# A change to a kernel

A Trainium2 kernel in raw Bass. Each change is traced through the code before it is run; then its result is given, and at the end why.

## The inputs

From the reference program:

~~~python
kernel_name = 'mk_conv_preact_d2_conv_nchw64_23bea6'
_drawn_inputs = setup_inputs
def setup_inputs(seed: int = 0):
    np.random.seed(seed)
    _w = jnp.asarray
    def _rec_inputs():
        import jax
        import jax.numpy as jnp
        _gk = jax.random.key(seed)
        x = -0.0003929 + 0.9999 * jax.random.normal(jax.random.fold_in(_gk, 1), (256, 64, 32, 32), jnp.float32)
        return x
    x = _rec_inputs()
    def _L0_conv_setup():
        import jax, jax.numpy as jnp
        import numpy as np
        B, T = (4, 64)
        HID = 64
        HT, WD = (32, 32)
        def log_g(x):
            return jnp.where(x >= 0, jnp.log(jnp.maximum(x, 0) + 0.5), -jax.nn.softplus(-x))
        key = jax.random.key(seed)
        k1, k2, k3 = jax.random.split(key, 3)
        x = jax.random.normal(k1, (B * T, HID, HT, WD), dtype=jnp.float32)
        conv_w = jax.random.normal(k2, (3 * HID, HID, 3, 3), dtype=jnp.float32) * 0.05
        conv_b = jax.random.normal(k3, (3 * HID,), dtype=jnp.float32) * 0.05
        h0 = jnp.zeros((B, HID, HT, WD), dtype=jnp.float32)
        return {'x': x, 'conv_w': conv_w, 'conv_b': conv_b, 'h0': h0}
    _L0_conv_all = _L0_conv_setup()
    _L0_conv_in = {k: v for k, v in _L0_conv_all.items() if k in ('conv_w', 'conv_b', 'h0', )}
    del _L0_conv_all
    def _L1_conv_setup():
        import jax, jax.numpy as jnp
        import numpy as np
        EPS = 0.001
        key = jax.random.key(seed)
        k1, k2 = jax.random.split(key)
        B, C, W, H = (16, 64, 256, 256)
        x = jax.random.normal(k1, (B, C, W, H), dtype=jnp.float32)
        keep = (jax.random.uniform(k2, (B, W, H)) < 0.3).astype(jnp.float32)
        x = x * keep[:, None, :, :]
        return {'x': x}
    _L1_conv_all = _L1_conv_setup()
    _L1_conv_in = {k: v for k, v in _L1_conv_all.items() if k in ()}
    del _L1_conv_all
    return {
        "x": x,
        "L0_conv_conv_w": _L0_conv_in["conv_w"],
        "L0_conv_conv_b": _L0_conv_in["conv_b"],
        "L0_conv_h0": _L0_conv_in["h0"],
    }
def setup_inputs(seed=0):
    import zlib
    import numpy as np
    out = dict(_drawn_inputs(seed))
    spreads = {'L0_conv_h0': (0.0, 0.8)}
    factors = {}
    for name, (base, spread) in spreads.items():
        noise = np.random.default_rng([zlib.crc32(name.encode()), seed]).standard_normal(out[name].shape)
        drawn = base * np.exp(spread * noise) if base else spread * noise
        out[name] = jnp.asarray(drawn.astype(out[name].dtype))
    for name, factor in factors.items():
        out[name] = (out[name] * factor).astype(out[name].dtype)
    return out
~~~

## The kernel

This version passes the check below. Parts that the changes do not touch are left out, as marked.

~~~python
import concourse.bass as bass
from concourse import mybir
from contextlib import ExitStack
SEQS, STEPS, CH, SIDE = 4, 64, 64, 32
PX = SIDE * SIDE
PAD = SIDE + 2
PP = PAD * PAD
HALF = PX // 2
ROWS = SIDE // 2
TAPS = 9
GROUPS = STEPS
TILES = 2
NT = GROUPS * TILES
XRING = 4
GN_EPS, BN_EPS = 1e-5, 1e-3
XSCALE = 512.0
WSCALE = 4096.0
COPIES = 8
PASSES = [(0, t, t) for t in range(9)] + [(1, t, t + 3) for t in range(3)] + [(1, t, t) for t in range(6, 9)]
K_S1, K_S2, K_MEAN, K_RSTD, K_FIRST, K_COUNT, K_END = 0, 2, 4, 6, 8, 10, 11
C_IDENT, C_PAIR, C_FOLD, C_SPREAD, C_OWN, C_ALL, C_ROW, C_SUM, C_FIRST, C_END = (
    0, 128, 256, 384, 896, 1152, 1664, 1792, 1824, 1825)
# ... lines 23 to 30 left out
        for image in range(2):
# ... lines 32 to 38 left out
    for image in range(2):
# ... lines 40 to 42 left out
    def __init__(self, i, plus, times=4):
        self.i, self.plus, self.times = i, plus, times
    def __add__(self, n):
        return At(self.i, self.plus + n, self.times)
    def exists(self):
        return self.i is not None or 0 <= self.plus < GROUPS
    def value(self, each, more=0):
        known = each * self.plus + more
        return known if self.i is None else self.i * (each * self.times) + known
    def round(self, ring, each, more=0):
        known = each * (self.plus // ring) + more
        return known if self.i is None else self.i * (each * (self.times // ring)) + known
    def done(self, each):
        return self.value(each, each) if self.i is not None else each * min(self.plus + 1, GROUPS)
    def slot(self, ring):
        return self.plus % ring
def wait(engine, semaphore, value):
    if not isinstance(value, int) or value > 0:
        engine.wait_ge(semaphore, value)
def preact_kernel(nc, x, conv_w, conv_b, h0, table, out, x1_dram, mask_dram):
    f32, f16, bf16, i32 = mybir.dt.float32, mybir.dt.float16, mybir.dt.bfloat16, mybir.dt.int32
    ALU = mybir.AluOpType
    ACT = mybir.ActivationFunctionType
    AX = mybir.AxisListType.X
# ... lines 67 to 71 left out
    ctx = ExitStack()
    with ctx:
        def sb(name, shape, dt=f32):
            return ctx.enter_context(nc.sbuf_tensor(name, shape, dt))
        def sem(name):
            return ctx.enter_context(nc.semaphore(name))
        consts = sb("consts", [128, C_END])
        spread = sb("spread", [128, 4, 128], bf16)
        ident16 = sb("ident16", [128, 128], f16)
        wst = sb("wst", [128, 15, 128], f16)
        bias = sb("bias", [128, 1])
        bias_half = sb("bias_half", [128, 1])
        unscale = sb("unscale", [128, 1])
        X = sb("X", [128, XRING * TILES, PX])
        XN = sb("XN", [128, TILES, PX])
        XH = sb("XH", [128, TILES, PP], f16)
        XL = sb("XL", [128, TILES, PP], f16)
        U = sb("U", [128, 8, PP], f16)
        Z = sb("Z", [128, 8, PP], f16)
        F = sb("F", [128, TILES, PX])
        S = sb("S", [128, TILES, PX])
        Tc = sb("Tc", [128, TILES, PX])
        H = sb("H", [128, TILES, 2, PX])
        Y = sb("Y", [128, TILES, PX])
        MK = sb("MK", [128, 4, HALF], bf16)
        bn1 = sb("bn1", [128, TILES, 12])
        bn2 = sb("bn2", [128, TILES, 12])
        mv1 = sb("mv1", [128, TILES, 2])
        mv2 = sb("mv2", [128, TILES, 2])
        mg1 = sb("mg1", [128, TILES])
        dm1 = sb("dm1", [128, TILES])
        dm2 = sb("dm2", [128, TILES])
        ve1 = sb("ve1", [128, TILES])
        ve2 = sb("ve2", [128, TILES])
        pw1 = sb("pw1", [128, TILES])
        r1 = sb("r1", [128, TILES])
        power = sb("power", [128, TILES])
        xscale = sb("xscale", [128, TILES])
        idle = sb("idle", [128, 2])
        keep = sb("keep", [128, 4, K_END])
        kept = sb("kept", [128, GROUPS, K_END])
# ... lines 113 to 119 left out
        coef_b = sb("coef_b", [128, GROUPS, TILES])
        coef_c = sb("coef_c", [128, GROUPS, TILES])
        conv = ctx.enter_context(nc.psum_tensor("conv", [128, 2, PX], f32))
        bcast = ctx.enter_context(nc.psum_tensor("bcast", [128, PX], f32))
        sums = ctx.enter_context(nc.psum_tensor("sums", [128, HALF], f32))
        stat = ctx.enter_context(nc.psum_tensor("stat", [128, HALF], f32))
        names = """consts_in h0_in weights_in prep zeroed transposed split_ready setup_done h_init
            xn_ready xh_ready xl_ready conv_done evac_done g_ready fh_ready h_ready x1_ready
            bn1_done bn2_done st1_ready st2_ready avg1_done avg2_done link1 link2 ve1_ready ve2_ready pw1_done
            r1_ready r2_ready y_ready sums_done mask_ready bc_done ym_ready sq_done stored
            counts_ready counts_out fold folded pow_in pow_out coef_ready
            bc2_done t_done w_done first_fixed out_ready""".split()
        s = {n: sem(n) for n in names}
        loaded = [sem(f"loaded{n}") for n in range(XRING)]
        copied = [sem(f"copied{p}") for p in range(2)]
        mask_out = [sem(f"mask_out{p}") for p in range(2)]
        out_stored = [sem(f"out_stored{p}") for p in range(2)]
        back_in = [sem(f"back_in{n}") for n in range(XRING)]
        def wprep(p):
            return conv[:, 0, :].bitcast(f16)[:, 128 * p:128 * (p + 1)]
        def results(g):
            return (F, S)[g.slot(2)]
        def step_of(v, g):
            if g.i is None:
                return v[g.plus]
            return v[bass.ds(g.value(1), 1)].rearrange("a c p -> (a c) p")
        def images_of(v, g, image):
            v = v[image::2]
            if g.i is None:
                return v[:, g.plus].rearrange("k c p -> c k p")
            return v[:, bass.ds(g.value(1), 1)].rearrange("k a c p -> (a c) k p")
        def operand_slot(g, image, k):
            return 4 * g.slot(2) + 2 * image + k
        def kept_of(g, column=None, t=kept):
            cols = slice(None) if column is None else slice(column, column + 1)
            if g.i is None:
                return t[:, g.plus, cols]
            return t[:, bass.ds(g.value(1), 1), cols].rearrange("p a b -> p (a b)")
        def group_of_x(g):
            slot = TILES * g.slot(XRING)
            return X[:, slot:slot + TILES, :].rearrange("p k x -> p (k x)")
        def mask_rows(slot):
            return MK[0:128:16, slot, :]
        inner = lambda t, k: t[:, k, :].rearrange("p (a b) -> p a b", b=PAD)[:, 1:1 + SIDE, 1:1 + SIDE]
        square = lambda ap: ap.rearrange("p (a b) -> p a b", b=SIDE)
        rows_of = lambda image: slice(CH * image, CH * (image + 1))
        block = ctx.enter_context(nc.Block())
        @block.sync
        def _(sp):
            sp.dma_start(consts[:, :], table).then_inc(s["consts_in"], 16)
            def wait_all(*pairs):
                pairs = [(semaphore, v if isinstance(v, int) else sp.snap(sp.to_reg(v))) for semaphore, v in pairs]
                sp.wait_ge(s["consts_in"], 16)
                for semaphore, value in pairs:
                    wait(sp, semaphore, value)
# ... lines 175 to 181 left out
            def load(g):
                if not g.exists():
                    return
                wait_all((s["y_ready"], (g + -XRING).value(TILES, TILES)),
                         (s["stored"], (g + -XRING).value(16, 16)))
                slot = TILES * g.slot(XRING)
                for image in range(2):
                    sp.dma_start(X[rows_of(image), slot:slot + TILES, :], images_of(x_v, g, image))\
                        .then_inc(loaded[g.slot(XRING)], 16)
            def copies(g):
                if not g.exists():
                    return
                wait_all((s["xl_ready"], g.value(TILES, TILES)),
                         (s["conv_done"], (g + -2).value(4, 4)))
                done, n = copied[g.slot(2)], SIDE * PAD
                for image in range(2):
                    slot = operand_slot(g, image, 0)
                    both, of = slice(slot, slot + TILES), rows_of(image)
                    sp.dma_start(U[0:CH, both, :], XH[of, :, :]).then_inc(done, 16)
                    sp.dma_start(U[CH:128, both, :], XL[of, :, :]).then_inc(done, 16)
                    sp.dma_start(Z[0:CH, both, 0:n], XH[of, :, 0:n]).then_inc(done, 16)
                    sp.dma_start(Z[CH:128, both, 0:n], XH[of, :, PAD:PAD + n]).then_inc(done, 16)
            def store(g):
                if not g.exists():
                    return
                wait_all((s["x1_ready"], g.value(TILES, TILES)))
                sp.dma_start(step_of(x1_dram, g), group_of_x(g)).then_inc(s["stored"], 16)
            def store_mask(g):
                if not g.exists():
                    return
                wait_all((s["mask_ready"], g.value(1, 1)))
                sp.dma_start(step_of(mask_dram, g), mask_rows(g.slot(2))).then_inc(mask_out[g.slot(2)], 16)
            def step(g):
                copies(g + 1)
                store(g + -1)
                store_mask(g + -2)
                load(g + 3)
            load(At(None, 0))
            load(At(None, 1))
            for seq in range(SEQS):
                sp.dma_start(H[rows_of(seq % 2), seq // 2, 1, :], h0_v[seq]).then_inc(s["h0_in"], 16)
            wait(sp, s["setup_done"], 1)
            for n in range(-1, 4):
                step(At(None, n))
# ... lines 226 to 228 left out
            for n in range(60, GROUPS + 2):
                step(At(None, n))
            sp.wait_ge(s["stored"], 16 * GROUPS)
            for p in range(2):
                sp.wait_ge(mask_out[p], 16 * (GROUPS // 2))
            sp.wait_ge(s["y_ready"], NT)
            sp.wait_ge(s["bc_done"], NT)
            def fetch(g):
                if not g.exists():
                    return
                before = (g + -XRING).value(TILES, TILES)
                wait_all((s["t_done"], before), (s["w_done"], before), (s["bc2_done"], before))
                done = back_in[g.slot(XRING)]
                sp.dma_start(group_of_x(g), step_of(x1_dram, g)).then_inc(done, 16)
                sp.dma_start(mask_rows(g.slot(XRING)), step_of(mask_dram, g)).then_inc(done, 16)
            def put(g):
                if not g.exists():
                    return
                wait_all((s["out_ready"], g.value(TILES, TILES)))
                for image in range(2):
                    sp.dma_start(images_of(out_v, g, image), results(g)[rows_of(image), :, :])\
                        .then_inc(out_stored[g.slot(2)], 16)
# ... lines 251 to 262 left out
            for p in range(2):
                sp.wait_ge(out_stored[p], 32 * (GROUPS // 2))
        @block.tensor
        def _(pe):
            mm = nc.tensor.matmul
            pe.wait_ge(s["split_ready"], 1)
            split = XN[:, 0, :].bitcast(f16)
            for p, (low, first_tap, next_tap) in enumerate(PASSES):
                part = split[:, low * 1024:low * 1024 + CH * TAPS].rearrange("p (c t) -> p t c", t=TAPS)
                for n, tap in enumerate((first_tap, next_tap)):
                    last = nc.tensor.transpose(wprep(p)[CH * n:CH * (n + 1), :], part[:, tap, :], ident16[:, :])
            last.then_inc(s["transposed"], 1)
            pe.wait_ge(s["setup_done"], 1)
            def unit(g, k, image):
                if not g.exists():
                    return
                if image == 0:
                    wait(pe, copied[g.slot(2)], g.round(2, 16 * COPIES, 16 * COPIES))
                wait(pe, s["evac_done"], g.value(4, 2 * k + image - 1))
                slot = operand_slot(g, image, k)
                for p, (low, tap, _) in enumerate(PASSES):
                    operand = Z if 9 <= p < 12 else U
                    ky, kx = divmod(tap, 3)
                    padded = operand[:, slot, :].rearrange("p (a b) -> p a b", b=PAD)
                    for h in range(2):
                        at = h * ROWS + ky
                        last = mm(conv[:, image, h * HALF:(h + 1) * HALF], wst[:, p, :],
                                  padded[:, at:at + ROWS, kx:kx + SIDE], start=(p == 0), stop=(p == len(PASSES) - 1))
                last.then_inc(s["conv_done"], 1)
            def average(g, mv, ready, to, done, read1, read2):
                if not g.exists():
                    return
                wait(pe, s[ready], g.done(1))
                wait(pe, s["ve1_ready"], read1)
                wait(pe, s["ve2_ready"], read2)
                mm(stat[:, to:to + 4], consts[:, C_PAIR:C_PAIR + 128], mv[:, :, :].rearrange("p k m -> p (k m)"),
                   start=True, stop=True).then_inc(s[done], 1)
            def channel_sums(g):
                if not g.exists():
                    return
                wait(pe, s["y_ready"], g.value(TILES, TILES))
                wait(pe, s["mask_ready"], g.value(1, 0))
                for chunk in range(4):
                    k, h = divmod(chunk, 2)
                    last = mm(sums[32 * chunk:32 * chunk + 32, :], consts[:, C_SUM:C_SUM + 32],
                              Y[:, k, h * HALF:(h + 1) * HALF], start=True, stop=True)
                last.then_inc(s["sums_done"], 1)
            def spread_mask(g, k):
                if not g.exists():
                    return
                wait(pe, s["mask_ready"], g.value(1, 1))
                wait(pe, s["ym_ready"], g.value(TILES, k))
                for h in range(2):
                    last = mm(bcast[:, h * HALF:(h + 1) * HALF], spread[:, 2 * k + h, :], MK[:, g.slot(2), :],
                              start=True, stop=True)
                last.then_inc(s["bc_done"], 1)
            def step(g):
                unit(g, 0, 0)
                channel_sums(g + -2)
                unit(g, 0, 1)
                average(g + -1, mv2, "st2_ready", 4, "avg2_done", (g + 1).done(1), (g + -2).done(1))
                spread_mask(g + -2, 0)
                unit(g, 1, 0)
                average(g + 2, mv1, "st1_ready", 0, "avg1_done", (g + 1).done(1), (g + -1).done(1))
                spread_mask(g + -2, 1)
                unit(g, 1, 1)
            for n in range(-2, 4):
                step(At(None, n))
# ... lines 331 to 361 left out
        def _(act):
            def high(g, k):
                if not g.exists():
                    return
                wait(act, s["xn_ready"], g.value(TILES, k + 1))
                before = g + -1
                wait(act, copied[before.slot(2)], before.round(2, 16 * COPIES, 16 * COPIES))
                nc.scalar.activation(inner(XH, k), square(XN[:, k, :]), ACT.Copy).then_inc(s["xh_ready"], 1)
            def gates(g, k, image):
                if not g.exists():
                    return
                wait(act, s["conv_done"], g.value(4, 2 * k + image + 1))
                wait(act, s["h_ready"], g.value(TILES, k - TILES + 1))
                to, a, b = rows_of(image), slice(0, CH), slice(CH, 128)
                nc.scalar.activation(F[to, k, :], conv[a, image, :], ACT.Sigmoid, bias=bias[a, :], scale=unscale[a, :])
                nc.scalar.activation(S[to, k, :], conv[b, image, :], ACT.Sigmoid, bias=bias[b, :], scale=unscale[b, :])
                nc.scalar.activation(Tc[to, k, :], conv[b, image, :], ACT.Identity, bias=bias_half[b, :],
                                     scale=unscale[b, :]).then_inc(s["evac_done"], 1)
            def squares(g, k):
                if not g.exists():
                    return
                wait(act, s["ym_ready"], g.value(TILES, k + 1))
                nc.scalar.activation(Y[:, k, :], Y[:, k, :], ACT.Square, accum_out=keep[:, g.slot(4), K_S2 + k:K_S2 + k + 1])\
                    .then_inc(s["sq_done"], 1)
            def step(g):
                gates(g + -1, 1, 1)
                high(g + 1, 0)
                high(g + 1, 1)
                gates(g, 0, 0)
                gates(g, 0, 1)
                squares(g + -2, 0)
                gates(g, 1, 0)
                squares(g + -2, 1)
            act.wait_ge(s["h0_in"], 64)
            for k in range(TILES):
                nc.scalar.activation(H[:, k, 0, :], H[:, k, 1, :], ACT.Sigmoid).then_inc(s["h_init"], 1)
# ... lines 398 to 400 left out
            with act.Fori(0, 14) as i:
                for q in range(4):
                    step(At(i, 4 + q))
            for n in range(60, GROUPS + 2):
                step(At(None, n))
            act.wait_ge(s["coef_ready"], 1)
            def affine(g):
                for k in range(TILES):
                    slot = TILES * g.slot(XRING) + k
                    if k == 0:
                        wait(act, back_in[g.slot(XRING)], g.round(XRING, 32, 32))
                        wait(act, out_stored[g.slot(2)], (g + -2).round(2, 32, 32))
                    nc.scalar.activation(results(g)[:, k, :], X[:, slot, :], ACT.Identity,
                                         scale=kept_of(g, k, coef_a), bias=kept_of(g, k, coef_b))\
                        .then_inc(s["w_done"], 1)
# ... lines 416 to 422 left out
        @block.gpsimd
        def _(pool):
            nc.gpsimd.memset(power[:, :], -0.5)
            nc.gpsimd.memset(xscale[:, :], XSCALE)
            nc.gpsimd.memset(XH[:, :, :], 0.0)
            nc.gpsimd.memset(XL[:, :, :], 0.0)
            nc.gpsimd.memset(MK[:, :, :], 0.0).then_inc(s["zeroed"], 1)
            pool.wait_ge(s["zeroed"], 1)
            def low(g, k):
                if not g.exists():
                    return
                wait(pool, s["xh_ready"], g.value(TILES, k + 1))
                before = g + -1
                wait(pool, copied[before.slot(2)], before.round(2, 16 * COPIES, 16 * COPIES))
                nc.gpsimd.tensor_tensor(inner(XL, k), square(XN[:, k, :]), inner(XH, k), ALU.subtract)\
                    .then_inc(s["xl_ready"], 1)
            def add_h(g, k):
                if not g.exists():
                    return
                wait(pool, s["h_ready"], g.value(TILES, k + 1))
                at = X[:, TILES * g.slot(XRING) + k, :]
                nc.gpsimd.tensor_tensor(at, at, H[:, k, g.slot(2), :], ALU.add).then_inc(s["x1_ready"], 1)
            def rstd1(g):
                if not g.exists():
                    return
                wait(pool, s["ve1_ready"], g.value(1, 1))
                nc.gpsimd.tensor_tensor(pw1[:, :], ve1[:, :], power[:, :], ALU.pow).then_inc(s["pw1_done"], 1)
                wait(pool, s["pw1_done"], g.value(1, 1))
                nc.gpsimd.tensor_tensor(r1[:, :], pw1[:, :], xscale[:, :], ALU.mult)\
                    .then_inc(s["r1_ready"], 1)
            def rstd2(g):
                if not g.exists():
                    return
                wait(pool, s["ve2_ready"], g.value(1, 1))
                nc.gpsimd.tensor_tensor(keep[:, g.slot(4), K_RSTD:K_RSTD + TILES], ve2[:, :], power[:, :], ALU.pow).then_inc(s["r2_ready"], 1)
            def step(g):
                low(g + 1, 0)
                low(g + 1, 1)
                add_h(g + -1, 1)
                rstd2(g + -1)
                add_h(g, 0)
                rstd1(g + 2)
            for n in range(-2, 4):
                step(At(None, n))
            with pool.Fori(0, 14) as i:
                for q in range(4):
                    step(At(i, 4 + q))
            for n in range(60, GROUPS + 1):
                step(At(None, n))
            pool.wait_ge(s["pow_in"], 1)
            nc.gpsimd.tensor_tensor(end[:, 9:10], end[:, 8:9], power[:, 0:1], ALU.pow)\
                .then_inc(s["pow_out"], 1)
        @block.vector
        def _(dve):
            v = nc.vector
            prepared = [0]
            def then(ins):
                prepared[0] += 1
                ins.then_inc(s["prep"], 1)
                dve.wait_ge(s["prep"], prepared[0])
# ... lines 483 to 513 left out
            def stats1(g):
                if not g.exists():
                    return
                dve.wait_ge(loaded[g.slot(XRING)], g.round(XRING, 32, 32))
                for k in range(TILES):
                    at = X[:, TILES * g.slot(XRING) + k, :]
                    v.bn_stats(bn1[:, k, 0:6], at[:, 0:HALF])
                    v.bn_stats(bn1[:, k, 6:12], at[:, HALF:PX]).then_inc(s["bn1_done"], 1)
                wait(dve, s["bn1_done"], g.value(TILES, TILES))
                v.tensor_copy(idle[:, 0:1], idle[:, 1:2])
                for k in range(TILES):
                    last = v.bn_aggr(mv1[:, k, :], bn1[:, k, :])
                last.then_inc(s["st1_ready"], 1)
            def stats2(g):
                if not g.exists():
                    return
                for k in range(TILES):
                    wait(dve, s["x1_ready"], g.value(TILES, k + 1))
                    at = X[:, TILES * g.slot(XRING) + k, :]
                    v.bn_stats(bn2[:, k, 0:6], at[:, 0:HALF])
                    v.bn_stats(bn2[:, k, 6:12], at[:, HALF:PX]).then_inc(s["bn2_done"], 1)
                wait(dve, s["bn2_done"], g.value(TILES, TILES))
                v.tensor_copy(idle[:, 0:1], idle[:, 1:2])
                for k in range(TILES):
                    last = v.bn_aggr(mv2[:, k, :], bn2[:, k, :])
                last.then_inc(s["st2_ready"], 1)
            def finish(g, at, mv, mean, dm, ve, averaged, link, ready):
                wait(dve, s[averaged], g.done(1))
                pair = stat[:, at:at + 4].rearrange("p (k m) -> p m k", m=2)
                v.tensor_copy(mean, pair[:, 0, :])
                v.tensor_tensor(dm[:, :], mv[:, :, 0], pair[:, 0, :], ALU.subtract).then_inc(s[link], 1)
                wait(dve, s[link], g.value(2, 1))
                v.tensor_tensor(dm[:, :], dm[:, :], dm[:, :], ALU.mult).then_inc(s[link], 1)
                wait(dve, s[link], g.value(2, 2))
                v.scalar_tensor_tensor(ve[:, :], dm[:, :], GN_EPS, pair[:, 1, :], ALU.add, ALU.add)\
                    .then_inc(s[ready], 1)
            def finish1(g):
                if not g.exists():
                    return
                wait(dve, s["r1_ready"], g.value(1, 0))
                finish(g, 0, mv1, mg1[:, :], dm1, ve1, "avg1_done", "link1", "ve1_ready")
            def finish2(g):
                if not g.exists():
                    return
                wait(dve, s["r2_ready"], g.value(1, 0))
                finish(g, 4, mv2, keep[:, g.slot(4), K_MEAN:K_MEAN + TILES], dm2, ve2, "avg2_done", "link2", "ve2_ready")
            def normalise1(g, k):
                if not g.exists():
                    return
                wait(dve, s["r1_ready"], g.done(1))
                wait(dve, s["xl_ready"], g.value(TILES, k - TILES + 1))
                v.tensor_scalar(XN[:, k, :], X[:, TILES * g.slot(XRING) + k, :], mg1[:, k:k + 1], r1[:, k:k + 1],
                                ALU.subtract, ALU.mult).then_inc(s["xn_ready"], 1)
            def recur(g, k):
                if not g.exists():
                    return
                wait(dve, s["evac_done"], g.value(4, 2 * k + 2))
                wait(dve, s["x1_ready"], g.value(TILES, k - 2 * TILES + 1))
                f, c, i = F[:, k, :], Tc[:, k, :], S[:, k, :]
                v.tensor_tensor(c, c, i, ALU.max).then_inc(s["g_ready"], 1)
                wait(dve, s["g_ready"], g.value(TILES, k + 1))
                v.scalar_tensor_tensor(i, f, 1.0, c, ALU.subtract, ALU.mult)
                v.tensor_tensor(f, f, H[:, k, (g + 1).slot(2), :], ALU.mult).then_inc(s["fh_ready"], 1)
                wait(dve, s["fh_ready"], g.value(TILES, k + 1))
                v.tensor_tensor(H[:, k, g.slot(2), :], f, i, ALU.subtract).then_inc(s["h_ready"], 1)
            def mask(g):
                if not g.exists():
                    return
                wait(dve, s["sums_done"], g.done(1))
                wait(dve, mask_out[g.slot(2)], (g + -2).round(2, 16, 16))
                v.tensor_scalar(MK[:, g.slot(2), :], sums[:, :], 0.0, None, ALU.not_equal, ALU.add,
                                accum_out=keep[:, g.slot(4), K_COUNT:K_COUNT + 1]).then_inc(s["mask_ready"], 1)
            def masked(g, k):
                if not g.exists():
                    return
                wait(dve, s["bc_done"], g.value(TILES, k + 1))
                v.scalar_tensor_tensor(Y[:, k, :], bcast[:, :], 1.0, Y[:, k, :], ALU.mult, ALU.mult,
                                       accum_out=keep[:, g.slot(4), K_S1 + k:K_S1 + k + 1]).then_inc(s["ym_ready"], 1)
            def store_kept(g):
                if not g.exists():
                    return
                wait(dve, s["sq_done"], g.done(TILES))
                wait(dve, s["ym_ready"], g.done(TILES))
                v.tensor_copy(kept_of(g), keep[:, g.slot(4), :])
            def normalise2(g):
                if not g.exists():
                    return
                wait(dve, s["r2_ready"], g.done(1))
                for k in range(TILES):
                    wait(dve, s["sq_done"], g.value(TILES, k - TILES + 1))
                    mean, rstd = (keep[:, g.slot(4), c + k:c + k + 1] for c in (K_MEAN, K_RSTD))
                    v.tensor_scalar(Y[:, k, :], X[:, TILES * g.slot(XRING) + k, :], mean, rstd,
                                    ALU.subtract, ALU.mult).then_inc(s["y_ready"], 1)
                wait(dve, s["y_ready"], g.done(TILES))
                v.tensor_copy(keep[:, g.slot(4), K_FIRST:K_FIRST + TILES], Y[:, :, 0])
            def step(g):
                normalise1(g + 1, 0)
                normalise1(g + 1, 1)
                recur(g + -1, 1)
                mask(g + -2)
                stats1(g + 2)
                stats2(g + -1)
                masked(g + -2, 0)
                finish2(g + -1)
                recur(g, 0)
                masked(g + -2, 1)
                store_kept(g + -3)
                finish1(g + 2)
                normalise2(g + -1)
            for n in range(-2, 4):
                step(At(None, n))
            with dve.Fori(0, 14) as i:
                for q in range(4):
                    step(At(i, 4 + q))
            for n in range(60, GROUPS + 3):
                step(At(None, n))
            v.tensor_copy(end[:, 0:1], kept[:, 0, 0:1]).then_inc(s["counts_ready"], 1)
            dve.wait_ge(s["counts_out"], 1)
# ... lines 632 to 688 left out
def kernel(**inputs):
# ... lines 690 to 697 left out
    for name, a in arrays.items():
        args.append(nc.dram_tensor(name, a.shape, mybir.dt.from_np(a.dtype), kind="ExternalInput").ap())
    out = nc.dram_tensor("out_dram", (SEQS * STEPS, CH, SIDE, SIDE), mybir.dt.float32, kind="ExternalOutput").ap()
    x1 = nc.dram_tensor("x1_dram", (GROUPS, 128, TILES * PX), mybir.dt.float32, kind="Internal").ap()
    masks = nc.dram_tensor("mask_dram", (GROUPS, 8, HALF), mybir.dt.bfloat16, kind="Internal").ap()
# ... lines 703 to 706 left out
~~~

## The check

Each version is built for the chip and then run in the instruction-level simulator with its race detector on. The run must end, and the outputs must be finite and agree with the reference within bounds. A version can fail by a data race, a semaphore race, a deadlock, NaN or inf, wrong values, a read of memory that it has not written, or a refusal by the build. The simulator fills memory that was never written with NaN and refuses most reads of bytes that still belong to an earlier tile. The race detector takes semaphore waits and drains, with what follows from them, as order. Queue order serves between TensorE's matmuls and transposes, except in the row-tile case below; on another engine it does not order a compute instruction's write after an earlier compute instruction's read, whatever the distance. It also counts as data races, when nothing orders them, two engines on one PSUM bank and 32-partition quadrant, reads included; two matmuls from different row tiles of one tiling mode into one bank and quadrant; and two Pool instructions in which different Q7 cores both read or both write the same 16 partitions, the cores being counted from each operand's start partition. A wait on an engine's compute instruction covers its earlier compute instructions. Most reads of SBUF or PSUM bytes last written under another tensor's name are refused, padding included.

## Change 1, to the kernel above

~~~diff
--- before.py
+++ after.py
@@ -15,8 +15,9 @@
 GN_EPS, BN_EPS = 1e-5, 1e-3
 XSCALE = 512.0
 WSCALE = 4096.0
-COPIES = 8
-PASSES = [(0, t, t) for t in range(9)] + [(1, t, t + 3) for t in range(3)] + [(1, t, t) for t in range(6, 9)]
+COPIES = 12
+PASSES = ([("parts", 0, t, t) for t in range(9)] + [("rows", 1, t, t + 3) for t in range(3)]
+          + [("columns", 1, 6, 7), ("parts", 1, 8, 8)])
 K_S1, K_S2, K_MEAN, K_RSTD, K_FIRST, K_COUNT, K_END = 0, 2, 4, 6, 8, 10, 11
 C_IDENT, C_PAIR, C_FOLD, C_SPREAD, C_OWN, C_ALL, C_ROW, C_SUM, C_FIRST, C_END = (
     0, 128, 256, 384, 896, 1152, 1664, 1792, 1824, 1825)
@@ -78,7 +79,7 @@
         consts = sb("consts", [128, C_END])
         spread = sb("spread", [128, 4, 128], bf16)
         ident16 = sb("ident16", [128, 128], f16)
-        wst = sb("wst", [128, 15, 128], f16)
+        wst = sb("wst", [128, len(PASSES), 128], f16)
         bias = sb("bias", [128, 1])
         bias_half = sb("bias_half", [128, 1])
         unscale = sb("unscale", [128, 1])
@@ -87,26 +88,24 @@
         XH = sb("XH", [128, TILES, PP], f16)
         XL = sb("XL", [128, TILES, PP], f16)
         U = sb("U", [128, 8, PP], f16)
-        Z = sb("Z", [128, 8, PP], f16)
+        Z = sb("Z", [128, 8, SIDE * PAD], f16)
+        V = sb("V", [128, 8, SIDE * PAD], f16)
         F = sb("F", [128, TILES, PX])
         S = sb("S", [128, TILES, PX])
         Tc = sb("Tc", [128, TILES, PX])
         H = sb("H", [128, TILES, 2, PX])
-        Y = sb("Y", [128, TILES, PX])
+        Y = sb("Y", [128, 2 * TILES, PX])
+        MB = sb("MB", [128, 2, TILES, PX], bf16)
         MK = sb("MK", [128, 4, HALF], bf16)
         bn1 = sb("bn1", [128, TILES, 12])
         bn2 = sb("bn2", [128, TILES, 12])
-        mv1 = sb("mv1", [128, TILES, 2])
-        mv2 = sb("mv2", [128, TILES, 2])
-        mg1 = sb("mg1", [128, TILES])
-        dm1 = sb("dm1", [128, TILES])
-        dm2 = sb("dm2", [128, TILES])
-        ve1 = sb("ve1", [128, TILES])
-        ve2 = sb("ve2", [128, TILES])
-        pw1 = sb("pw1", [128, TILES])
-        r1 = sb("r1", [128, TILES])
-        power = sb("power", [128, TILES])
-        xscale = sb("xscale", [128, TILES])
+        mv = sb("mv", [128, 2 * TILES, 2])
+        dm = sb("dm", [128, 2 * TILES])
+        ve = sb("ve", [128, 2 * TILES])
+        pw = sb("pw", [128, 2 * TILES])
+        norm = sb("norm", [128, 2, 2 * TILES])
+        power = sb("power", [128, 2 * TILES])
+        scales = sb("scales", [128, 2 * TILES])
         idle = sb("idle", [128, 2])
         keep = sb("keep", [128, 4, K_END])
         kept = sb("kept", [128, GROUPS, K_END])
@@ -120,18 +119,18 @@
         coef_b = sb("coef_b", [128, GROUPS, TILES])
         coef_c = sb("coef_c", [128, GROUPS, TILES])
         conv = ctx.enter_context(nc.psum_tensor("conv", [128, 2, PX], f32))
-        bcast = ctx.enter_context(nc.psum_tensor("bcast", [128, PX], f32))
         sums = ctx.enter_context(nc.psum_tensor("sums", [128, HALF], f32))
         stat = ctx.enter_context(nc.psum_tensor("stat", [128, HALF], f32))
         names = """consts_in h0_in weights_in prep zeroed transposed split_ready setup_done h_init
             xn_ready xh_ready xl_ready conv_done evac_done g_ready fh_ready h_ready x1_ready
-            bn1_done bn2_done st1_ready st2_ready avg1_done avg2_done link1 link2 ve1_ready ve2_ready pw1_done
-            r1_ready r2_ready y_ready sums_done mask_ready bc_done ym_ready sq_done stored
+            bn1_done bn2_done pairs_ready pairs_done link ve_ready power_done
+            r_ready y_ready sums_done mask_ready ym_ready sq_done stored
             counts_ready counts_out fold folded pow_in pow_out coef_ready
             bc2_done t_done w_done first_fixed out_ready""".split()
         s = {n: sem(n) for n in names}
         loaded = [sem(f"loaded{n}") for n in range(XRING)]
         copied = [sem(f"copied{p}") for p in range(2)]
+        spread_in = [sem(f"spread_in{p}") for p in range(2)]
         mask_out = [sem(f"mask_out{p}") for p in range(2)]
         out_stored = [sem(f"out_stored{p}") for p in range(2)]
         back_in = [sem(f"back_in{n}") for n in range(XRING)]
@@ -193,7 +192,7 @@
                     return
                 wait_all((s["xl_ready"], g.value(TILES, TILES)),
                          (s["conv_done"], (g + -2).value(4, 4)))
-                done, n = copied[g.slot(2)], SIDE * PAD
+                done, n, used, below = copied[g.slot(2)], SIDE * PAD, SIDE * PAD - 2, 2 * PAD
                 for image in range(2):
                     slot = operand_slot(g, image, 0)
                     both, of = slice(slot, slot + TILES), rows_of(image)
@@ -201,6 +200,8 @@
                     sp.dma_start(U[CH:128, both, :], XL[of, :, :]).then_inc(done, 16)
                     sp.dma_start(Z[0:CH, both, 0:n], XH[of, :, 0:n]).then_inc(done, 16)
                     sp.dma_start(Z[CH:128, both, 0:n], XH[of, :, PAD:PAD + n]).then_inc(done, 16)
+                    sp.dma_start(V[0:CH, both, 0:used], XH[of, :, below:below + used]).then_inc(done, 16)
+                    sp.dma_start(V[CH:128, both, 0:used], XH[of, :, below + 1:below + 1 + used]).then_inc(done, 16)
             def store(g):
                 if not g.exists():
                     return
@@ -211,11 +212,23 @@
                     return
                 wait_all((s["mask_ready"], g.value(1, 1)))
                 sp.dma_start(step_of(mask_dram, g), mask_rows(g.slot(2))).then_inc(mask_out[g.slot(2)], 16)
+            def spread_mask(g):
+                if not g.exists():
+                    return
+                wait_all((mask_out[g.slot(2)], g.round(2, 16, 16)),
+                         (s["ym_ready"], (g + -2).value(TILES, TILES)))
+                rows = step_of(mask_dram, g).rearrange("(c i) x -> i c x", i=2)
+                for image in range(2):
+                    sp.dma_start(MB[rows_of(image), g.slot(2), :, :].rearrange("p k x -> p (k x)")
+                                 .rearrange("p (c x) -> p c x", x=HALF),
+                                 rows[image:image + 1].broadcast_to([CH, 2 * TILES, HALF]))\
+                        .then_inc(spread_in[g.slot(2)], 16)
             def step(g):
                 copies(g + 1)
+                store_mask(g + -2)
                 store(g + -1)
-                store_mask(g + -2)
                 load(g + 3)
+                spread_mask(g + -2)
             load(At(None, 0))
             load(At(None, 1))
             for seq in range(SEQS):
@@ -232,7 +245,6 @@
             for p in range(2):
                 sp.wait_ge(mask_out[p], 16 * (GROUPS // 2))
             sp.wait_ge(s["y_ready"], NT)
-            sp.wait_ge(s["bc_done"], NT)
             def fetch(g):
                 if not g.exists():
                     return
@@ -267,7 +279,7 @@
             mm = nc.tensor.matmul
             pe.wait_ge(s["split_ready"], 1)
             split = XN[:, 0, :].bitcast(f16)
-            for p, (low, first_tap, next_tap) in enumerate(PASSES):
+            for p, (_, low, first_tap, next_tap) in enumerate(PASSES):
                 part = split[:, low * 1024:low * 1024 + CH * TAPS].rearrange("p (c t) -> p t c", t=TAPS)
                 for n, tap in enumerate((first_tap, next_tap)):
                     last = nc.tensor.transpose(wprep(p)[CH * n:CH * (n + 1), :], part[:, tap, :], ident16[:, :])
@@ -280,23 +292,20 @@
                     wait(pe, copied[g.slot(2)], g.round(2, 16 * COPIES, 16 * COPIES))
                 wait(pe, s["evac_done"], g.value(4, 2 * k + image - 1))
                 slot = operand_slot(g, image, k)
-                for p, (low, tap, _) in enumerate(PASSES):
-                    operand = Z if 9 <= p < 12 else U
+                for p, (operand, _, tap, _) in enumerate(PASSES):
                     ky, kx = divmod(tap, 3)
-                    padded = operand[:, slot, :].rearrange("p (a b) -> p a b", b=PAD)
+                    first_row = ky - 2 if operand == "columns" else ky
+                    padded = dict(parts=U, rows=Z, columns=V)[operand][:, slot, :].rearrange("p (a b) -> p a b", b=PAD)
                     for h in range(2):
-                        at = h * ROWS + ky
+                        at = h * ROWS + first_row
                         last = mm(conv[:, image, h * HALF:(h + 1) * HALF], wst[:, p, :],
                                   padded[:, at:at + ROWS, kx:kx + SIDE], start=(p == 0), stop=(p == len(PASSES) - 1))
                 last.then_inc(s["conv_done"], 1)
-            def average(g, mv, ready, to, done, read1, read2):
-                if not g.exists():
-                    return
-                wait(pe, s[ready], g.done(1))
-                wait(pe, s["ve1_ready"], read1)
-                wait(pe, s["ve2_ready"], read2)
-                mm(stat[:, to:to + 4], consts[:, C_PAIR:C_PAIR + 128], mv[:, :, :].rearrange("p k m -> p (k m)"),
-                   start=True, stop=True).then_inc(s[done], 1)
+            def average(g):
+                wait(pe, s["pairs_ready"], g.value(1, 3))
+                wait(pe, s["ve_ready"], g.value(1, 2))
+                mm(stat[:, 0:4 * TILES], consts[:, C_PAIR:C_PAIR + 128], mv[:, :, :].rearrange("p k m -> p (k m)"),
+                   start=True, stop=True).then_inc(s["pairs_done"], 1)
             def channel_sums(g):
                 if not g.exists():
                     return
@@ -305,26 +314,14 @@
                 for chunk in range(4):
                     k, h = divmod(chunk, 2)
                     last = mm(sums[32 * chunk:32 * chunk + 32, :], consts[:, C_SUM:C_SUM + 32],
-                              Y[:, k, h * HALF:(h + 1) * HALF], start=True, stop=True)
+                              Y[:, TILES * g.slot(2) + k, h * HALF:(h + 1) * HALF], start=True, stop=True)
                 last.then_inc(s["sums_done"], 1)
-            def spread_mask(g, k):
-                if not g.exists():
-                    return
-                wait(pe, s["mask_ready"], g.value(1, 1))
-                wait(pe, s["ym_ready"], g.value(TILES, k))
-                for h in range(2):
-                    last = mm(bcast[:, h * HALF:(h + 1) * HALF], spread[:, 2 * k + h, :], MK[:, g.slot(2), :],
-                              start=True, stop=True)
-                last.then_inc(s["bc_done"], 1)
             def step(g):
                 unit(g, 0, 0)
                 channel_sums(g + -2)
                 unit(g, 0, 1)
-                average(g + -1, mv2, "st2_ready", 4, "avg2_done", (g + 1).done(1), (g + -2).done(1))
-                spread_mask(g + -2, 0)
+                average(g)
                 unit(g, 1, 0)
-                average(g + 2, mv1, "st1_ready", 0, "avg1_done", (g + 1).done(1), (g + -1).done(1))
-                spread_mask(g + -2, 1)
                 unit(g, 1, 1)
             for n in range(-2, 4):
                 step(At(None, n))
@@ -381,7 +378,8 @@
                 if not g.exists():
                     return
                 wait(act, s["ym_ready"], g.value(TILES, k + 1))
-                nc.scalar.activation(Y[:, k, :], Y[:, k, :], ACT.Square, accum_out=keep[:, g.slot(4), K_S2 + k:K_S2 + k + 1])\
+                at = Y[:, TILES * g.slot(2) + k, :]
+                nc.scalar.activation(at, at, ACT.Square, accum_out=keep[:, g.slot(4), K_S2 + k:K_S2 + k + 1])\
                     .then_inc(s["sq_done"], 1)
             def step(g):
                 gates(g + -1, 1, 1)
@@ -389,9 +387,9 @@
                 high(g + 1, 1)
                 gates(g, 0, 0)
                 gates(g, 0, 1)
-                squares(g + -2, 0)
+                squares(g + -3, 0)
                 gates(g, 1, 0)
-                squares(g + -2, 1)
+                squares(g + -3, 1)
             act.wait_ge(s["h0_in"], 64)
             for k in range(TILES):
                 nc.scalar.activation(H[:, k, 0, :], H[:, k, 1, :], ACT.Sigmoid).then_inc(s["h_init"], 1)
@@ -401,7 +399,7 @@
             with act.Fori(0, 14) as i:
                 for q in range(4):
                     step(At(i, 4 + q))
-            for n in range(60, GROUPS + 2):
+            for n in range(60, GROUPS + 3):
                 step(At(None, n))
             act.wait_ge(s["coef_ready"], 1)
             def affine(g):
@@ -423,7 +421,9 @@
         @block.gpsimd
         def _(pool):
             nc.gpsimd.memset(power[:, :], -0.5)
-            nc.gpsimd.memset(xscale[:, :], XSCALE)
+            nc.gpsimd.memset(scales[:, 0:TILES], XSCALE)
+            nc.gpsimd.memset(scales[:, TILES:2 * TILES], 1.0)
+            nc.gpsimd.memset(mv[:, :, :], 0.0)
             nc.gpsimd.memset(XH[:, :, :], 0.0)
             nc.gpsimd.memset(XL[:, :, :], 0.0)
             nc.gpsimd.memset(MK[:, :, :], 0.0).then_inc(s["zeroed"], 1)
@@ -442,26 +442,17 @@
                 wait(pool, s["h_ready"], g.value(TILES, k + 1))
                 at = X[:, TILES * g.slot(XRING) + k, :]
                 nc.gpsimd.tensor_tensor(at, at, H[:, k, g.slot(2), :], ALU.add).then_inc(s["x1_ready"], 1)
-            def rstd1(g):
-                if not g.exists():
-                    return
-                wait(pool, s["ve1_ready"], g.value(1, 1))
-                nc.gpsimd.tensor_tensor(pw1[:, :], ve1[:, :], power[:, :], ALU.pow).then_inc(s["pw1_done"], 1)
-                wait(pool, s["pw1_done"], g.value(1, 1))
-                nc.gpsimd.tensor_tensor(r1[:, :], pw1[:, :], xscale[:, :], ALU.mult)\
-                    .then_inc(s["r1_ready"], 1)
-            def rstd2(g):
-                if not g.exists():
-                    return
-                wait(pool, s["ve2_ready"], g.value(1, 1))
-                nc.gpsimd.tensor_tensor(keep[:, g.slot(4), K_RSTD:K_RSTD + TILES], ve2[:, :], power[:, :], ALU.pow).then_inc(s["r2_ready"], 1)
+            def rstd(g):
+                wait(pool, s["ve_ready"], g.value(1, 3))
+                nc.gpsimd.tensor_tensor(pw[:, :], ve[:, :], power[:, :], ALU.pow).then_inc(s["power_done"], 1)
+                wait(pool, s["power_done"], g.value(1, 3))
+                nc.gpsimd.tensor_tensor(norm[:, 1, :], pw[:, :], scales[:, :], ALU.mult).then_inc(s["r_ready"], 1)
             def step(g):
                 low(g + 1, 0)
                 low(g + 1, 1)
                 add_h(g + -1, 1)
-                rstd2(g + -1)
+                rstd(g)
                 add_h(g, 0)
-                rstd1(g + 2)
             for n in range(-2, 4):
                 step(At(None, n))
             with pool.Fori(0, 14) as i:
@@ -522,8 +513,7 @@
                 wait(dve, s["bn1_done"], g.value(TILES, TILES))
                 v.tensor_copy(idle[:, 0:1], idle[:, 1:2])
                 for k in range(TILES):
-                    last = v.bn_aggr(mv1[:, k, :], bn1[:, k, :])
-                last.then_inc(s["st1_ready"], 1)
+                    v.bn_aggr(mv[:, k, :], bn1[:, k, :])
             def stats2(g):
                 if not g.exists():
                     return
@@ -535,34 +525,28 @@
                 wait(dve, s["bn2_done"], g.value(TILES, TILES))
                 v.tensor_copy(idle[:, 0:1], idle[:, 1:2])
                 for k in range(TILES):
-                    last = v.bn_aggr(mv2[:, k, :], bn2[:, k, :])
-                last.then_inc(s["st2_ready"], 1)
-            def finish(g, at, mv, mean, dm, ve, averaged, link, ready):
-                wait(dve, s[averaged], g.done(1))
-                pair = stat[:, at:at + 4].rearrange("p (k m) -> p m k", m=2)
-                v.tensor_copy(mean, pair[:, 0, :])
-                v.tensor_tensor(dm[:, :], mv[:, :, 0], pair[:, 0, :], ALU.subtract).then_inc(s[link], 1)
-                wait(dve, s[link], g.value(2, 1))
-                v.tensor_tensor(dm[:, :], dm[:, :], dm[:, :], ALU.mult).then_inc(s[link], 1)
-                wait(dve, s[link], g.value(2, 2))
+                    v.bn_aggr(mv[:, TILES + k, :], bn2[:, k, :])
+            def statistics(g):
+                stats1(g + 2)
+                stats2(g + -1)
+                v.tensor_copy(idle[:, 0:1], idle[:, 1:2]).then_inc(s["pairs_ready"], 1)
+            def finish(g):
+                wait(dve, s["pairs_done"], g.value(1, 3))
+                wait(dve, s["r_ready"], g.value(1, 2))
+                pair = stat[:, 0:4 * TILES].rearrange("p (k m) -> p m k", m=2)
+                v.tensor_copy(norm[:, 0, :], pair[:, 0, :])
+                v.tensor_tensor(dm[:, :], mv[:, :, 0], pair[:, 0, :], ALU.subtract).then_inc(s["link"], 1)
+                wait(dve, s["link"], g.value(2, 5))
+                v.tensor_tensor(dm[:, :], dm[:, :], dm[:, :], ALU.mult).then_inc(s["link"], 1)
+                wait(dve, s["link"], g.value(2, 6))
                 v.scalar_tensor_tensor(ve[:, :], dm[:, :], GN_EPS, pair[:, 1, :], ALU.add, ALU.add)\
-                    .then_inc(s[ready], 1)
-            def finish1(g):
-                if not g.exists():
-                    return
-                wait(dve, s["r1_ready"], g.value(1, 0))
-                finish(g, 0, mv1, mg1[:, :], dm1, ve1, "avg1_done", "link1", "ve1_ready")
-            def finish2(g):
-                if not g.exists():
-                    return
-                wait(dve, s["r2_ready"], g.value(1, 0))
-                finish(g, 4, mv2, keep[:, g.slot(4), K_MEAN:K_MEAN + TILES], dm2, ve2, "avg2_done", "link2", "ve2_ready")
+                    .then_inc(s["ve_ready"], 1)
             def normalise1(g, k):
                 if not g.exists():
                     return
-                wait(dve, s["r1_ready"], g.done(1))
+                wait(dve, s["r_ready"], g.value(1, 1))
                 wait(dve, s["xl_ready"], g.value(TILES, k - TILES + 1))
-                v.tensor_scalar(XN[:, k, :], X[:, TILES * g.slot(XRING) + k, :], mg1[:, k:k + 1], r1[:, k:k + 1],
+                v.tensor_scalar(XN[:, k, :], X[:, TILES * g.slot(XRING) + k, :], norm[:, 0, k:k + 1], norm[:, 1, k:k + 1],
                                 ALU.subtract, ALU.mult).then_inc(s["xn_ready"], 1)
             def recur(g, k):
                 if not g.exists():
@@ -586,8 +570,9 @@
             def masked(g, k):
                 if not g.exists():
                     return
-                wait(dve, s["bc_done"], g.value(TILES, k + 1))
-                v.scalar_tensor_tensor(Y[:, k, :], bcast[:, :], 1.0, Y[:, k, :], ALU.mult, ALU.mult,
+                wait(dve, spread_in[g.slot(2)], g.round(2, 32, 32))
+                at = Y[:, TILES * g.slot(2) + k, :]
+                v.scalar_tensor_tensor(at, MB[:, g.slot(2), k, :], 1.0, at, ALU.mult, ALU.mult,
                                        accum_out=keep[:, g.slot(4), K_S1 + k:K_S1 + k + 1]).then_inc(s["ym_ready"], 1)
             def store_kept(g):
                 if not g.exists():
@@ -598,34 +583,35 @@
             def normalise2(g):
                 if not g.exists():
                     return
-                wait(dve, s["r2_ready"], g.done(1))
-                for k in range(TILES):
-                    wait(dve, s["sq_done"], g.value(TILES, k - TILES + 1))
-                    mean, rstd = (keep[:, g.slot(4), c + k:c + k + 1] for c in (K_MEAN, K_RSTD))
-                    v.tensor_scalar(Y[:, k, :], X[:, TILES * g.slot(XRING) + k, :], mean, rstd,
+                wait(dve, s["r_ready"], g.value(1, 4))
+                Yg = Y[:, TILES * g.slot(2):TILES * g.slot(2) + TILES, :]
+                for k in range(TILES):
+                    wait(dve, s["sq_done"], (g + -2).value(TILES, k + 1))
+                    mean, rstd = (norm[:, n, TILES + k:TILES + k + 1] for n in range(2))
+                    v.tensor_scalar(Yg[:, k, :], X[:, TILES * g.slot(XRING) + k, :], mean, rstd,
                                     ALU.subtract, ALU.mult).then_inc(s["y_ready"], 1)
+                v.tensor_copy(keep[:, g.slot(4), K_MEAN:K_RSTD + TILES].rearrange("p (n k) -> p n k", n=2),
+                              norm[:, :, TILES:2 * TILES])
                 wait(dve, s["y_ready"], g.done(TILES))
-                v.tensor_copy(keep[:, g.slot(4), K_FIRST:K_FIRST + TILES], Y[:, :, 0])
+                v.tensor_copy(keep[:, g.slot(4), K_FIRST:K_FIRST + TILES], Yg[:, :, 0])
             def step(g):
                 normalise1(g + 1, 0)
                 normalise1(g + 1, 1)
                 recur(g + -1, 1)
                 mask(g + -2)
-                stats1(g + 2)
-                stats2(g + -1)
-                masked(g + -2, 0)
-                finish2(g + -1)
+                statistics(g)
+                masked(g + -3, 0)
+                finish(g)
                 recur(g, 0)
-                masked(g + -2, 1)
-                store_kept(g + -3)
-                finish1(g + 2)
+                masked(g + -3, 1)
+                store_kept(g + -4)
                 normalise2(g + -1)
             for n in range(-2, 4):
                 step(At(None, n))
             with dve.Fori(0, 14) as i:
                 for q in range(4):
                     step(At(i, 4 + q))
-            for n in range(60, GROUPS + 3):
+            for n in range(60, GROUPS + 4):
                 step(At(None, n))
             v.tensor_copy(end[:, 0:1], kept[:, 0, 0:1]).then_inc(s["counts_ready"], 1)
             dve.wait_ge(s["counts_out"], 1)
~~~

### Trace

1. Hunks in order.
 - COPIES becomes 12; PASSES has 14 entries; wst shrinks to match.
 - Z shrinks to 1088 elements per slot; new V, MB and a four-slot Y; mv, dm, ve, pw, norm and scales join both statistics.
 - PSUM bcast goes, with the semaphores bc_done, st1/st2_ready, avg1/avg2_done and the r1/r2 family; pairs_ready, pairs_done, link, ve_ready, power_done, r_ready and spread_in come.
 - SP: two more copies per image, store_mask moved earlier, spread_mask by DMA.
 - PE: operand choice, one `average(g)`, Y slots, spread_mask removed.
 - ACT: squares at g-3, tail to GROUPS + 3.
 - Pool: mv and scales memsets, one `rstd(g)`.
 - DVE: statistics, finish, masked at g-3, store_kept at g-4, normalise2, tail to GROUPS + 4.

2. Do the copies count right? There are six DMAs per image and two images, so 12, which equals COPIES. V's upper half reads XH from 69 to 1155, inside 1156. PE reads V with first_row 0, h=1, rows 16 to 31, kx 0: the last element is 31*34+31 = 1085, below used = 1086. Z is read for taps 0..2, so at ky=0 the last row is 31, inside 1088. Both hold. V's halves are XH from row 2 at columns 0 and 1, matching taps 6 and 7 of `("columns", 1, 6, 7)`.

3. Space. Printed tensors: consts, spread, ident16 and wst 12164; X 32768; XN 8192; XH and XL 9248; U 18496; Z and V 34816; F, S, Tc 24576; H 16384; Y 16384; MB 8192; MK 4096; keep, kept, coefficients and small ones about 5000. That is about 190000 bytes against roughly 212992 usable, by the Trainium skill's SBUF page. The tensors of lines 113 to 119 are not printed, so the total is not complete.

4. Is the mask DMA ordered? spread_mask waits `mask_out[...]` at g.round(2,16,16), so the DRAM rows of group g have landed. Group 5: 16*2+16 = 48, the third odd-parity store. The MB slot is reused after `ym_ready` of g-2 reaches both tiles, so DVE's reads are over. spread_in has one semaphore per parity; group g+2's increments start only after masked(g), which itself waited for g's full 32. No mixed counts. Row 2*chunk+image goes to MB[image rows, chunk], chunk = 2k+h, so the shape [64, 4, 512] fits.

5. Y slots. normalise2(g-1) in step g overwrites group g-3's slot after `sq_done` of (g-3).value(2, k+1). ACT does squares(g-3) in its own step g, after masked(g-3), which DVE issues earlier in step g. PE's channel_sums(g-3) precedes mask(g-3), hence masked(g-3). Closed, with no cycle: squares(g-3,1) sits behind gates(g,1,0), which needs unit(g,1,0) and h_ready of g-1.

6. The shared statistics, steady state. Step g: bn_aggr writes mv, the idle copy increments pairs_ready to g+3, PE's average waits for g+3 and for ve_ready g+2, so stat is not overwritten while DVE reads it. finish waits pairs_done g+3 and r_ready g+2, so ve and dm are free. link: step -2 waits 1 and 2; step g waits 2g+5 and 2g+6. norm[:,1] is written by Pool after ve_ready g+3, which comes after DVE's earlier reads of norm. normalise1(g+1) waits r_ready g+2, the result of step g-1, which is the one that held stats1(g+1). normalise2(g-1) waits (g-1)+4 = g+3, step g. mv slots 2 and 3 have Pool's zero before the first bn2; whether DVE's left-out setup waits `zeroed` before its first mv write is not printed.

7. keep slots. store_kept(g-4) reads slot g%4 in step g; normalise2(g) writes that slot in step g+1, after DVE's wait on pairs_done of step g+1, which follows pairs_ready behind the read. Closed.

8. The start. Step -2: DVE runs stats1(0), pairs_ready 1; PE average(-2) waits 1 and 0; pairs_done 1; DVE finish waits 1 and 0, ve_ready 1; Pool rstd(-2) waits 1, r_ready 1. All three loops begin at -2, so counts agree.

9. The end. Neither average, finish, statistics nor rstd has `if not g.exists(): return` any more. Do all three engines run the same number of steps? DVE's last loop is `range(60, GROUPS + 4)`, n = 60..67. Pool's tail, outside every hunk, stays `for n in range(60, GROUPS + 1)`, n = 60..64. Pool's r_ready increments: 6 (n = -2..3), 56 (Fori), 5 (60..64), 67 in all.

10. DVE step 65: finish waits r_ready >= 65+2 = 67, met by rstd(64). It increments ve_ready to 68. normalise2(64) does not exist, so nothing more is asked. Step 66: normalise1(67), recur(65,1) and mask(64) return; statistics(66) increments pairs_ready to 69; masked(63,0) is possible. Then `finish(g)` with g = At(None, 66) waits `pairs_done` >= 69 and `r_ready` >= 68.

11. Can r_ready reach 68? Its only printed increment is in rstd. After n = 64 Pool goes to `pool.wait_ge(s["pow_in"], 1)`; DVE's final work comes after its loop, and a pow increment there would be no r_ready increment anyway. So r_ready stays at 67 and DVE stops. PE's tail is left out, so pairs_done cannot be settled, but it does not matter: the r_ready wait alone is unmeetable. masked(63,1) never runs, ACT's squares(63,1) waits for ym_ready 128 for ever, and coef_ready is not set.

12. Does a race come before? The added idle copy in statistics writes idle[:, 0:1] after another copy to it, a write after a write on one engine in order, with no read of that element between. The mv, norm, MB and Y accesses closed above. Whether the left-out `spread_again` names bcast is not shown.

13. Weighing: the tail mismatch is certain on every schedule and is reached after about 68 steps. The unprinted uses of bcast and the zeroed order are only possibilities. The forecast is a hang: DVE waits for r_ready 68 while Pool has given 67 and waits on pow_in.

Verdict before the run: it deadlocks (chance of passing: 3 in 100).

### Result

The version failed with a data race.

~~~text
RaceCondition: Single-core race (core 0)
WRITE(idle) without proper synchronization with prior op WRITE(idle) which is DVE instruction #37, but this WRITE is only synchronized with DVE instructions through #36.
Prior Instruction I-3527 : DVE TensorCopy wait:S[bn1_done]>=2 out=[dt.float32@idle_set:[[2, 128], [1, 1]]] in=[dt.float32@idle_set+1:[[2, 128], [1, 1]]] 
Current Instruction I-3530 : DVE TensorCopy out=[dt.float32@idle_set:[[2, 128], [1, 1]]] in=[dt.float32@idle_set+1:[[2, 128], [1, 1]]]  update:S[pairs_ready]++1
~~~

## Trying a fix

The prior instruction, I-3527, is the `idle` copy of `stats1(0)` in step -2: it waits for `bn1_done` 2, so DVE's own order is confirmed through bn_stats #36, and the copy is #37. Two bn_aggr follow, `stats2(-3)` returns, and the copy that the change added to `statistics` (I-3530) writes the same `idle[:, 0:1]` with no wait covering #37. Queue order, on which step 12 relied, does not serve on DVE. `pairs_ready` must still rise unconditionally after bn_aggr, so that copy needs a destination of its own; between its rounds, `pairs_done` orders it. An extra wait would need another count. Steps 9 to 11 found a second fault, the hang: DVE's steps 65 to 67 ask for statistics nobody needs. `statistics`, `finish` and PE's `average` must all end after step 64.

~~~diff
--- before.py
+++ after.py
@@ -108,4 +108,5 @@
         scales = sb("scales", [128, 2 * TILES])
         idle = sb("idle", [128, 2])
+        paired = sb("paired", [128, 1])
         keep = sb("keep", [128, 4, K_END])
         kept = sb("kept", [128, GROUPS, K_END])
@@ -303,4 +304,6 @@
                 last.then_inc(s["conv_done"], 1)
             def average(g):
+                if g.i is None and g.plus > GROUPS:
+                    return
                 wait(pe, s["pairs_ready"], g.value(1, 3))
                 wait(pe, s["ve_ready"], g.value(1, 2))
@@ -528,8 +531,12 @@
                     v.bn_aggr(mv[:, TILES + k, :], bn2[:, k, :])
             def statistics(g):
+                if g.i is None and g.plus > GROUPS:
+                    return
                 stats1(g + 2)
                 stats2(g + -1)
-                v.tensor_copy(idle[:, 0:1], idle[:, 1:2]).then_inc(s["pairs_ready"], 1)
+                v.tensor_copy(paired[:, :], idle[:, 1:2]).then_inc(s["pairs_ready"], 1)
             def finish(g):
+                if g.i is None and g.plus > GROUPS:
+                    return
                 wait(dve, s["pairs_done"], g.value(1, 3))
                 wait(dve, s["r_ready"], g.value(1, 2))
~~~

Each write of `paired` is followed by the `pairs_done` wait before the next one. The last statistics, for group 63 in `normalise2`, come from step 64, where `pairs_ready`, `pairs_done`, `ve_ready` and `r_ready` all reach 67; Pool already stops there. PE's unprinted tail likely reaches step 65, since `channel_sums(63)` needs it, and the guard covers that. `paired` adds a few bytes. What remains is the left-out second half, where a fault may still hide. Chance of passing: 75 in 100.

The patched version passed the check.

The run passed: neither the race nor a hang remains. "must still rise unconditionally" is false: the patch stops it after step 64, and until then each step's last bn_aggr could carry it. "must all end" is too strong for the hang: with `finish` alone ended, PE's step 65 would find its counts met. But the `paired` copies of steps 65 and 66 would then have no wait between them, so `statistics` has to end too, at the latest after step 65. Which guard was needed was not tested; PE's tail is a guess at left-out lines. The patch cures both faults and gives up nothing; it was not run on a chip.

## Why change 1 failed

The rule comes from the check: a later DVE write to the same bytes needs a wait or a drain that covers the earlier write, and queue order, which serves between TensorE's matmuls and transposes except in the row-tile case, does not serve on DVE. In the kernel before the change, each `idle` copy followed a wait on `bn1_done` or `bn2_done`, whose increment was issued after the previous copy and so covered it.

Only the checker objects to this pair: both copies take the same `idle[:, 1:2]`, and no printed line reads `idle[:, 0:1]`, so either order leaves the same bytes. The failing version would still stop later on a chip, by the count of `r_ready` (not run).

The trace in hindsight. Step 12 went wrong. It met the very pair and closed it with "a write after a write on one engine in order, with no read of that element between". That queue order suffices on DVE was assumed. Where `stats2` runs, no wait follows its own copy either, so the pair is uncovered there too. Step 6 had also passed over the copy as a plain increment.

The hang of steps 9 to 11 stands on recount: 6 + 56 + 5 = 67 increments of `r_ready`, against the 68 that `finish` asks in step 66. The failing version never got that far, because the race comes in step -2. Step 13 ranked the hang first, though the race is also certain and far earlier. The patched version does not have the hang: from g = 65 on, `g.plus > GROUPS` holds and `finish` returns.

To carry over. When a change adds a dummy instruction only to carry an increment, check its output against the last write of the same bytes on that engine, and find the wait or drain that orders the two; on DVE the checker does not take queue order for it.
